# A change to a kernel

A Trainium2 kernel in Tile. Each change is traced through the code before it is run; then its result is given, and at the end why.

## The inputs

The reference program's inputs, by name, type and shape:

~~~text
x: float32 [6250, 256]
src: int32 [200000]
dst: int32 [200000]
L0_gnn_W: float32 [256, 256]
L0_gnn_b: float32 [256]
L0_mix_Wqkv: float32 [768, 256]
L0_mix_ln1_g: float32 [256]
L0_mix_ln1_b: float32 [256]
L0_mix_W1: float32 [256, 256]
L0_mix_b1: float32 [256]
L0_mix_W2: float32 [256, 256]
L0_mix_b2: float32 [256]
L0_mix_ln2_g: float32 [256]
L0_mix_ln2_b: float32 [256]
L0_ffn_gate_w: float32 [256, 8]
L0_ffn_gate_b: float32 [8]
L0_ffn_w1: float32 [8, 256, 1024]
L0_ffn_b1: float32 [8, 1024]
L0_ffn_w2: float32 [8, 1024, 256]
L0_ffn_b2: float32 [8, 256]
~~~

## The kernel

This version passes the check below. Parts that the changes do not touch are left out, as marked.

~~~python
from contextlib import ExitStack
import concourse.bass as bass
import concourse.tile as tile
from concourse import mybir
from concourse._compat import with_exitstack
F32 = mybir.dt.float32
BF16 = mybir.dt.bfloat16
I32 = mybir.dt.int32
U8 = mybir.dt.uint8
FR = mybir.dt.float32r
AF = mybir.ActivationFunctionType
OP = mybir.AluOpType
AX = mybir.AxisListType
PSUM = bass.MemoryType.PSUM
DRAM = bass.MemoryType.DRAM
P = 128
N_NODES = 6250
N_EDGES = 200000
D = 256
NB = 49
TAIL = N_NODES - (NB - 1) * P
NT = (N_EDGES + P - 1) // P
LAST = N_EDGES - (NT - 1) * P
NC = (NT + P - 1) // P
SE = 64
LP, LR = 125, 25
LN = 8
SN, ST = 112, 7
SW = 384
TRASH = 6400
AGR = TRASH + P
GTS = [t for t in range(NB - 1) if t % 8 in (1, 4, 7)]
DTS = [NB - 1] + [t for t in range(NB - 1) if t not in GTS]
ND = len(DTS)
GN = 2
NG = P // GN
HI = NB * GN
NDC = (ND + 3) // 4
LS = 5
NS = (NG + LS - 1) // LS
NGB = len(GTS)
EB = 34
NGT = NGB * EB
NGC = (NGT + P - 1) // P
IC = 64
GB = 8
LAG = 6
AHEAD = 4
SIDE = 1.25
NX = 6
ALONE = 9
FIRST = 0.465
ROW = 2 * D + 2
N_EXP = 8
DFF = 1024
CAP = 977
SLOTS = N_EXP * CAP
NCT = (CAP + P - 1) // P
EPS = 1e-5
MOST = 250
FAR = 1.0e6
@with_exitstack
def graph_block_kernel(
    ctx: ExitStack,
    tc: tile.TileContext,
    x, src, dst, gnn_w, gnn_b, wqkv_t, ln1_g, ln1_b, w1_t, b1_c, w2_t, b2, ln2_g, ln2_b,
    gate_w, gate_b, fw1, fb1_c, fw2, fb2, out,
):
    nc = tc.nc
    V = nc.vector
    def rows(t):
        return P if t < NB - 1 else TAIL
    def node_rows(ap, t0, n):
        r = rows(t0)
        return ap[t0 * P:t0 * P + n * r, :].rearrange("(t p) d -> p t d", p=r)
    fours = [(t, 4) for t in range(0, NB - 1, 4)] + [(NB - 1, 1)]
    twos = [(t, 2) for t in range(0, NB - 1, 2)] + [(NB - 1, 1)]
    const = ctx.enter_context(tc.tile_pool(name="const", bufs=1))
    keep = ctx.enter_context(tc.tile_pool(name="keep", bufs=1))
    dram = ctx.enter_context(tc.tile_pool(name="dram", bufs=1, space=DRAM))
    def iota(pool, shape, name, pattern, base=0, mult=0, dtype=F32):
        o = pool.tile(shape, dtype, name=name)
        nc.gpsimd.iota(o, pattern=pattern, base=base, channel_multiplier=mult,
                       allow_small_or_imprecise_dtypes=True)
        return o
    g_dram = dram.tile([N_NODES, 2 * D], F32, name="g_dram")
    agg = dram.tile([AGR, D], F32, name="agg")
    deg_dram = dram.tile([AGR, 1], F32, name="deg_dram")
    idx_dram = dram.tile([P, NGC * P], I32, name="idx_dram")
    q_dram = dram.tile([len(twos), P, 2, 2 * P], F32, name="q_dram")
    xbuf = dram.tile([SLOTS, ROW], F32, name="xbuf")
    big = ctx.enter_context(tc.tile_pool(name="big", bufs=1))
    main = ExitStack()
    lists = main.enter_context(tc.tile_pool(name="lists", bufs=1))
    rel = lists.tile([P, NGC * P], BF16, name="rel")
    hiT = lists.tile([P, 4 * NDC, NG], U8, name="hiT")
    loT = lists.tile([P, 4 * NDC, NG], U8, name="loT")
    tabs = {}
    def table(t):
        k = t // 8
        if k not in tabs:
            where = (3, 4, 5, 0, 1, 2, 6)[k]
            tabs[k] = big.tile([P, min(8, NB - 8 * k), 2 * D], FR, name="tab", tag=f"T{where}")
            if k == NB // 8:
                V.tensor_copy(tabs[k][:, 0, :].rearrange("p (h d) -> p h d", h=2),
                              zeros.unsqueeze(1).to_broadcast([P, 2, D]))
        return tabs[k], t - 8 * k
    def rows_of(t0, n):
        o, at = table(t0)
        return o[:rows(t0), at:at + n, :]
    def source(t):
        o, at = table(t)
        return o[:, at, :]
    xs_in = [big.tile([P, 16, D], F32, name="x_in", tag=f"T{k}") for k in range(3)]
    wpool = main.enter_context(tc.tile_pool(name="wts", bufs=1))
    mx = main.enter_context(tc.tile_pool(name="mx", bufs=1))
    mps = main.enter_context(tc.tile_pool(name="mmps", bufs=3, space=PSUM))
    early = ExitStack()
    raw = early.enter_context(tc.tile_pool(name="raw", bufs=1, side="right"))
    x_last = raw.tile([P, 1, D], F32, name="x_last")
    rwx = ExitStack()
    rw = rwx.enter_context(tc.tile_pool(name="raww", bufs=2, side="right"))
    rps = early.enter_context(tc.tile_pool(name="rawps", bufs=1, space=PSUM))
    kps = early.enter_context(tc.tile_pool(name="kvps", bufs=1, space=PSUM))
    LE = LR * SE
    dl = raw.tile([LP, LE], I32, name="dl")
# ... lines 127 to 129 left out
    def load_w(ap, o, name, pool=wpool):
        w = pool.tile([P, 2, o], F32, name=name)
        nc.sync.dma_start(w, ap.rearrange("(c p) o -> p c o", p=P))
        return w
    def x_in(t0, n):
        r = rows(t0)
        return x_last[:r] if t0 == NB - 1 else xs_in[t0 // 16][:r, t0 % 16:t0 % 16 + n, :]
    def load_x(t0, n):
        nc.sync.dma_start(x_in(t0, n), node_rows(x, t0, n))
# ... lines 139 to 143 left out
    nx = raw.tile([LP, 1], I32, name="nx")
# ... lines 145 to 148 left out
    identr = const.tile([P, P], FR, name="ident")
    ident = identr.bitcast(F32)
    V.tensor_scalar(identr, jp, 0.0, None, op0=OP.is_equal)
    upto = const.tile([P, P], F32, name="upto")
    V.tensor_scalar(upto, jp, 0.0, None, op0=OP.is_ge)
    ones = const.tile([P, P], F32, name="ones")
    V.memset(ones, 1.0)
    pid = iota(const, [P, NB], "pid", [[P, NB]], mult=1)
    valid = const.tile([P, NB], F32, name="valid")
    V.tensor_scalar(valid, pid, float(N_NODES) - 0.5, None, op0=OP.is_lt)
    iota8 = iota(const, [P, N_EXP], "iota8", [[1, N_EXP]])
    iota8p = const.tile([P, N_EXP], F32, name="iota8p")
    V.tensor_scalar(iota8p, iota8, float(N_EXP), None, op0=OP.add)
    rowb = iota(const, [P, P], "rowb", [[1, P]], dtype=BF16)
    hib = iota(const, [P, HI], "hib", [[1, HI]], dtype=BF16)
    nz = SLOTS // P
    blank = raw.tile([P, nz, 2], F32, name="blank")
    V.memset(blank[:, :, 0:1], 0.0)
    V.memset(blank[:, :, 1:2].bitcast(I32), int(FAR))
    zeros = raw.tile([P, D], F32, name="zeros")
    V.memset(zeros, 0.0)
    mv = raw.tile([P, NB, 2], F32, name="mv")
    rstd = keep.tile([P, NB], F32, name="rstd")
    nmr = keep.tile([P, NB], F32, name="nmr")
    dinv = keep.tile([P, NB], F32, name="dinv")
    kvb = keep.tile([P, 2, 132], F32, name="kvb")
    base = keep.tile([P, N_EXP], F32, name="base")
    V.memset(base, 0.0)
    mstat = keep.tile([P, 6, 2], F32, name="mstat")
    V.memset(mstat, 1.0)
    def rsqrt(pool, o, v, add, name, bufs=1):
        r, w = v.shape
        def t(k):
            return pool.tile([P, w], F32, name=f"rs_{k}{name}", tag=f"rs_{k}{name}", bufs=bufs)[:r]
        h, s, y = t("h"), t("s"), t("y")
        V.tensor_scalar(h, v, add, -0.5, op0=OP.add, op1=OP.mult)
        V.tensor_scalar(y.bitcast(I32), h.bitcast(I32), -0.5, float(0x5F3759DF - 2 ** 22 - 2 ** 30),
                        op0=OP.mult, op1=OP.add)
        for k in range(3):
            V.tensor_mul(s, y, y)
            V.tensor_mul(s, s, h)
            V.scalar_tensor_tensor(o if k == 2 else y, s, 1.5, y, op0=OP.add, op1=OP.mult)
    def bank():
        return mps.tile([P, 512], F32, name="mm", tag="mm")
    def pair(tag, bufs, name):
        return mx.tile([P, 2, D], F32, name=name, tag=tag, bufs=bufs)
    def turn(s, r, n):
        tp = bank().rearrange("p (c m) -> p c m", c=2)
        for c in range(2):
            for i in range(n):
                nc.tensor.transpose(tp[:, c, i * r:(i + 1) * r], s[:r, i, c * P:(c + 1) * P], ident[:r, :r])
        return tp
    oneb = raw.tile([P, 1], BF16, name="oneb")
    V.memset(oneb, 1.0)
    nodef = iota(raw, [P, LN, ST], "nodef", [[1, LN], [LN * SN, ST]], mult=LN)
    negn = raw.tile([P, LN, ST], F32, name="negn")
# ... lines 205 to 207 left out
    p16 = raw.tile([P, 1], F32, name="p16")
# ... lines 209 to 212 left out
    grp2 = raw.tile([P, ST], F32, name="grp2")
    V.tensor_scalar(grp2, grp, 0.0, None, op0=OP.is_ge)
    V.scalar_tensor_tensor(grp, grp, 15.5, grp2, op0=OP.is_lt, op1=OP.mult)
    nxt = raw.tile([P, P], F32, name="nxt")
    V.tensor_scalar(nxt, jp, -1.0, None, op0=OP.is_equal)
    wrap = raw.tile([P, P], F32, name="wrap")
    V.tensor_scalar(wrap, jp, float(P - 1), None, op0=OP.is_equal)
    sel0 = raw.tile([P, P], F32, name="sel0")
# ... lines 221 to 224 left out
    idx = raw.tile([P, NGC * P], I32, name="idx")
    nth = raw.tile([P, NGC], F32, name="nth")
    V.tensor_reduce(nth, past, AX.X, OP.add)
    rid = iota(raw, [P, NGC], "rid", [[P, NGC]], mult=1)
    goff = raw.tile([P, NGC], F32, name="goff")
    V.scalar_tensor_tensor(goff, nth, -float(EB), rid, op0=OP.mult, op1=OP.add)
    V.tensor_scalar(goff, goff, float(EB), float(P), op0=OP.add, op1=OP.mult)
    onward = raw.tile([P, NGB], F32, name="onward")
# ... lines 233 to 235 left out
    gone = raw.tile([P, NGC, NGB], F32, name="gone")
    V.tensor_tensor(gone, past, onward.unsqueeze(1).to_broadcast([P, NGC, NGB]), op=OP.mult)
    nfirst = raw.tile([P, NGC], F32, name="nfirst")
    V.tensor_reduce(nfirst, gone, AX.X, OP.add)
    def eights(v):
        return v[:, :NB - 1].rearrange("p (k s) -> p k s", s=8)
    def gathered_of(v):
        return eights(v)[:, :, 1:8:3]
    def dense_of(o, v):
        five = o[:, 1:ND].rearrange("p (k s) -> p k s", s=5)
        for c0, c1, at in ((0, 1, 0), (1, 3, 2), (3, 5, 5)):
            V.tensor_copy(five[:, :, c0:c1], eights(v)[:, :, at:at + c1 - c0])
        for c0, c1 in ((0, 1), (ND, 4 * NDC)):
            if c0 < c1:
                V.tensor_copy(o[:, c0:c1], v[:, NB - 1:NB].to_broadcast([P, c1 - c0]))
    pid_d = raw.tile([P, 4 * NDC], F32, name="pid_d")
    dense_of(pid_d, pid)
    gov = raw.tile([P, NGC], F32, name="gov")
    V.tensor_scalar(gov, rid, float(NGT) - 0.5, None, op0=OP.is_lt)
    pg = iota(raw, [P, NG], "pg", [[GN, NG]])
    sel2 = raw.tile([P, 2, 2, NG], F32, name="sel2")
    V.memset(sel2, 0.0)
    for b in range(2):
        V.tensor_scalar(sel2[:, b, b, :], pg, pid[:, 0:1], None, op0=OP.is_equal)
    hmask = raw.tile([P, 4, 32], F32, name="hmask")
    nc.gpsimd.iota(hmask, pattern=[[-32, 4], [0, 32]], base=0, channel_multiplier=1,
                   allow_small_or_imprecise_dtypes=True)
    hm2 = raw.tile([P, 4, 32], F32, name="hm2")
# ... lines 264 to 266 left out
    for i in range(3):
        xn = raw.tile([P, 2, D + 1], F32, name=f"xn{i}")
# ... lines 269 to 271 left out
    odd = raw.tile([P, 7], F32, name="odd")
    V.memset(odd, 0.0)
    def spread(ap, pool, name, n=D):
        w = pool.tile([P, n], F32, name=name)
        nc.sync.dma_start(w, bass.AP(tensor=ap.tensor, offset=ap.offset, ap=[[0, P], [1, n]]))
        return w
    def columns(ap, name):
        w = wpool.tile([P, 2], F32, name=name)
        nc.sync.dma_start(w, ap.rearrange("(c p) -> p c", p=P))
        return w
# ... lines 282 to 285 left out
    b1_s = wpool.tile([P, 2], F32, name="b1_s")
# ... lines 287 to 296 left out
    kx_ps = kps.tile([P, 2, 512], F32, name="kx_ps")
    cr_ps = rps.tile([P, 512], F32, name="cr_ps")
    sm_ps = cr_ps[:, 128:]
    one_by_one = (dst.rearrange("(n o) -> n o", o=1), src.rearrange("(n o) -> n o", o=1))
    begin = raw.tile([P, NB + 1], F32, name="begin")
    V.memset(begin[:, NB:], float(N_EDGES))
    normed_to = [0]
    def x_stats(t1):
        while normed_to[0] < t1:
            next(stats)
            yield
    def by_eights():
        for t0 in range(0, NB, 8):
            t1 = min(NB, t0 + 8)
            for t in range(t0, t1):
                r = rows(t)
                six = rw.tile([P, 6], F32, name="six", tag="six", bufs=2)
# ... lines 314 to 321 left out
    def row_weights():
        w = raw.tile([P, NB], F32, name="w", tag="w")
        V.tensor_mul(w, rstd, dinv)
        nb = raw.tile([P, NB], F32, name="nb", tag="nb")
        V.scalar_tensor_tensor(nb, mv[:, :, 0], -1.0, w, op0=OP.mult, op1=OP.mult)
        return w, nb
    def in_parts(t0, n, z):
        o = rows_of(t0, n)
        nc.scalar.copy(o[:, :, :D], z)
        yield
        V.tensor_tensor(o[:, :, D:], z, o[:, :, :D].bitcast(F32), op=OP.subtract)
    def graph_rows(t0, n, w, nb, xs, whole):
        r = rows(t0)
        for i in range(n):
            V.tensor_scalar(xs[:, i, :], xs[:, i, :], w[:r, t0 + i:t0 + i + 1], nb[:r, t0 + i:t0 + i + 1],
                            op0=OP.mult, op1=OP.add)
        if whole:
            nc.sync.dma_start(node_rows(agg, t0, n), xs)
        yield
        yield from in_parts(t0, n, xs)
        nc.sync.dma_start(node_rows(g_dram, t0, n), rows_of(t0, n).bitcast(F32))
        yield
    def all_of(g):
        for _ in g:
            pass
    found = {}
    idxs = []
    def sources(c):
        if c * IC < NGT:
            idxs.append(lists.tile([P, IC], I32, name="idxc", tag="idxc", bufs=2))
            nc.sync.dma_start(idxs[c], idx_dram[:, c * IC:(c + 1) * IC])
    def search():
        lastf = raw.tile([LP, LR], F32, name="lastf")
        V.tensor_copy(lastf, dl[:, SE - 1::SE])
        cuts = (0, 4, ST)
        sums2 = [rps.tile([P, 512], F32, name="et_ps", tag="et_ps", bufs=2) for _ in range(2)]
        for g in range(LR):
            lt = rw.tile([LP, SN * ST], BF16, name="lt", tag="lt", bufs=2)
# ... lines 360 to 365 left out
        before = big.tile([P, 16, D], F32, name="before", tag="T5")[0:1, :ST, :SN]
        for h, copy in enumerate((V.tensor_copy, nc.scalar.copy)):
            c0, c1 = cuts[h:h + 2]
            copy(before[:, c0:c1, :], sums2[h][0:1, :(c1 - c0) * SN].rearrange("p (k n) -> p k n", n=SN))
        yield
        for k in range(ST):
            nc.tensor.matmul(cr_ps[:SN, k:k + 1], before[:, k, :], ones[0:1, 0:1], start=True, stop=True)
        at0 = raw.tile([SN, ST], F32, name="at0")
        V.tensor_scalar(at0, cr_ps[:SN, :ST], float(SE), float(N_EDGES - SW), op0=OP.mult, op1=OP.min)
        at0i = raw.tile([SN, ST], I32, name="at0i")
        V.tensor_copy(at0i, at0)
        ers = []
        def window(k):
            er = rw.tile([SN, SW], I32, name="er", tag="er", bufs=4)
            nc.gpsimd.indirect_dma_start(
                out=er, out_offset=None, in_=one_by_one[0],
                in_offset=bass.IndirectOffsetOnAxis(ap=at0i[:, k:k + 1], axis=0))
            ers.append(er)
# ... lines 384 to 386 left out
        cnt = raw.tile([SN, LN, ST], F32, name="cnt")
        for k in range(0, ST, 2):
            for i in range(LN):
                jr = rw.tile([SN, SW], BF16, name="jr", tag="jr", bufs=1)
                V.tensor_scalar(jr, ers[k], nodef[:SN, i, k:k + 1], None, op0=OP.is_lt, op1=OP.add,
                                accum_out=cnt[:, i, k:k + 1])
                if k + 1 < ST:
                    ja = rw.tile([SN, SW], BF16, name="ja", tag="ja", bufs=1)
# ... lines 395 to 402 left out
        full = found["full"] = raw.tile([SN, ST], F32, name="full")
        V.tensor_scalar(full, at0, float(N_EDGES - SW) - 0.5, None, op0=OP.is_lt)
        V.scalar_tensor_tensor(full, cnt[:, LN - 1, :], float(SW) - 0.5, full, op0=OP.is_ge, op1=OP.mult)
        V.tensor_tensor(cnt, cnt, at0.unsqueeze(1).to_broadcast([SN, LN, ST]), op=OP.add)
        mask = raw.tile([SN, LN * ST, ST], F32, name="mask")
        V.tensor_tensor(mask, cnt.rearrange("p i k -> p (i k)").unsqueeze(2).to_broadcast([SN, LN * ST, ST]),
                        grp[:SN].unsqueeze(1).to_broadcast([SN, LN * ST, ST]), op=OP.mult)
        be_ps = cr_ps[:, 64:64 + NB]
        for i in range(LN):
            pick = rw.tile([P, P], F32, name="pick", tag="pick", bufs=1)
# ... lines 413 to 421 left out
        deg = found["deg"] = raw.tile([P, NB], F32, name="deg")
# ... lines 423 to 425 left out
    def edge_lists():
        fb_ps = sm_ps[:, 64:64 + NGB]
        nc.tensor.matmul(fb_ps, sel0, gathered_of(begin), start=True, stop=True)
        fb = raw.tile([P, NGB], F32, name="fb")
        V.tensor_copy(fb, fb_ps)
        begin_d = raw.tile([P, 4 * NDC], F32, name="begin_d")
        dense_of(begin_d, begin)
        fd = raw.tile([P, NGB], F32, name="fd")
        V.tensor_copy(fd[:, 0:1], fb[:, 0:1])
        V.tensor_tensor(fd[:, 1:], fb[:, 1:], fb[:, :NGB - 1], op=OP.subtract)
        V.tensor_tensor(past, past, fd.unsqueeze(1).to_broadcast([P, NGC, NGB]), op=OP.mult)
        gst = raw.tile([P, NGC], F32, name="gst")
        V.tensor_reduce(gst, past, AX.X, OP.add)
        V.tensor_add(gst, gst, goff)
        V.scalar_tensor_tensor(gov, gst, float(N_EDGES - P) + 0.5, gov, op0=OP.is_gt, op1=OP.mult)
        gsi = raw.tile([P, NGC], I32, name="gsi")
        V.tensor_scalar(gsi, gst, float(N_EDGES - P), None, op0=OP.min)
        picked = []
        for k, v in enumerate((begin_d, pid_d)):
# ... lines 445 to 447 left out
            t = raw.tile([P, 2 * NDC], F32, name=f"picked{k}")
# ... lines 449 to 451 left out
        ei = raw.tile([P, 2 * NDC], I32, name="ei")
        V.tensor_scalar(ei, first, float(N_EDGES - P), None, op0=OP.min)
        yield
        def fetch(tiles, at):
            for w, a in zip(tiles, one_by_one):
                nc.gpsimd.indirect_dma_start(out=w, out_offset=None, in_=a,
                                             in_offset=bass.IndirectOffsetOnAxis(ap=at, axis=0))
        got = {}
        def ask(c):
            if c < NGC:
                got[c] = [rw.tile([P, P], I32, name=o, tag=o) for o in ("gd", "gs")]
                fetch(got[c], gsi[:, c:c + 1])
            elif c < NGC + NDC:
                d = 2 * (c - NGC)
                got[c] = [rw.tile([P, 2, P], I32, name=o, tag=k) for o, k in (("wd", "lt"), ("ws", "ws"))]
                for h in range(2):
                    fetch([w[:, h, :] for w in got[c]], ei[:, d + h:d + h + 1])
        vend = found["vend"] = raw.tile([P, 2 * NDC], F32, name="vend")
# ... lines 470 to 474 left out
        for c in range(NGC):
            if c % 4 == 0:
                et = [rps.tile([P, 512], F32, name="et_ps", tag="et_ps", bufs=2) for _ in range(2)]
# ... lines 478 to 486 left out
            if c % 4 == 3 or c == NGC - 1:
                done = slice((c - c % 4) * P, (c + 1) * P)
                for o, e in zip((rel, idx), et):
                    nc.scalar.copy(o[:, done], e[:, :(c % 4 + 1) * P])
                nc.sync.dma_start(idx_dram[:, done], idx[:, done])
                if c == 3:
# ... lines 493 to 495 left out
        for c in range(NDC):
            wd, ws = got.pop(NGC + c)
            hs = rw.tile([P, 2, P], I32, name="hs", tag="hs")
# ... lines 499 to 501 left out
            vl = rw.tile([P, 2, P], F32, name="vl", tag="vl", bufs=1)
            V.tensor_scalar(vl, kf, 0.0, None, op0=OP.is_ge)
            V.scalar_tensor_tensor(vl, kf, float(GN), vl, op0=OP.is_lt, op1=OP.mult)
            V.tensor_copy(vend[:, 2 * c:2 * c + 2], vl[:, :, P - 1])
            yield
# ... lines 507 to 511 left out
            V.tensor_scalar(kf, kf, 200.0, None, op0=OP.add)
            lf = hs.bitcast(F32)
            V.tensor_copy(lf, ws)
            yield
            for v, o in ((kf, hiT), (lf, loT)):
                et_ps = rps.tile([P, 512], F32, name="et_ps", tag="et_ps", bufs=2)
                for h in range(2):
                    nc.tensor.transpose(et_ps[:, h * P:(h + 1) * P], v[:, h, :], ident)
                nc.scalar.copy(o[:, 4 * c:4 * c + 4, :].rearrange("p b g -> p (b g)"), et_ps[:, :2 * P])
            ask(NGC + c + 2)
            yield
        V.scalar_tensor_tensor(vend, first, float(N_EDGES - P) - 0.5, vend, op0=OP.is_lt, op1=OP.mult)
    def checked():
        hl = LE // 2
        for i, w in ((0, hl), (1, hl - 1)):
            sh = rw.tile([LP, hl], BF16, name="sh", tag="sh", bufs=1)
            V.tensor_tensor(sh[:, :w], dl[:, i * hl:i * hl + w], dl[:, i * hl + 1:i * hl + w + 1], op=OP.is_gt)
            if w < hl:
                V.tensor_tensor(sh[:, w:], dl[:, LE - 1:], nx, op=OP.is_gt)
            V.tensor_reduce(odd[:LP, 5 * i:5 * i + 1], sh, AX.X, OP.add)
            yield
        V.tensor_reduce(odd[:, 1:2], found["vend"], AX.X, OP.add)
        V.tensor_reduce(odd[:SN, 2:3], found["full"], AX.X, OP.add)
        V.tensor_reduce(odd[:, 3:4], gov, AX.X, OP.add)
        wide = raw.tile([1, NGB], F32, name="wide")
        V.tensor_tensor(wide.rearrange("p (k s) -> p k s", s=3), gathered_of(begin[:1, 1:]), gathered_of(begin[:1]),
                        op=OP.subtract)
        V.tensor_scalar(wide, wide, float(EB * P) + 0.5, None, op0=OP.is_gt)
        V.tensor_reduce(odd[:1, 4:5], wide, AX.X, OP.add)
        V.tensor_scalar(found["deg"], found["deg"], MOST + 0.5, None, op0=OP.is_gt)
        V.tensor_reduce(odd[:, 6:7], found["deg"], AX.X, OP.add)
        yield
    def first_chain():
        yield from search()
        yield from x_stats(NB)
        w, nb = row_weights()
        lists = edge_lists()
        live = True
        again = {}
        def load_again(k):
            if k < len(twos) and 40 <= twos[k][0] < NB - 1:
                t0, n = twos[k]
                again[t0] = pair("G", 3, "xr")
                nc.sync.dma_start(again[t0], node_rows(x, t0, n))
        for k, (t0, n) in enumerate(twos):
            load_again(k + 2)
            for _ in graph_rows(t0, n, w, nb, again.get(t0, x_in(t0, n)), False):
                yield
                if live:
                    live = next(lists, "end") != "end"
        if live:
            yield from lists
        V.tensor_add(lb_s, lb_s, b2_s)
        yield from checked()
    def blanks(t, n):
        r = min(P, SLOTS - t * P)
        slots = xbuf[t * P:t * P + n * r, :].rearrange("(t p) d -> p t d", p=r)
        for c in range(2):
            nc.sync.dma_start(slots[:, :, c * D:(c + 1) * D], zeros[:r].unsqueeze(1).to_broadcast([r, n, D]))
        nc.sync.dma_start(slots[:, :, 2 * D:], blank[:r, :n, :])
    def first_passes():
        NGR = len(twos)
        xts, xnts = {}, {}
        late = []
        def load(gi):
            if NX <= gi < NGR:
                t0, n = twos[gi]
                xts[gi] = pair("X", 3, "xt")
                nc.sync.dma_start(xts[gi][:rows(t0), :n, :], node_rows(x, t0, n))
        def normed(gi):
            t0, n = twos[gi]
            r = rows(t0)
            all_of(x_stats(t0 + n))
            xn = xns[gi % 3]
            for i in range(n):
                v = xts[gi][:r, i, :] if gi >= NX else x_in(t0 + i, 1)[:, 0, :]
                nc.scalar.activation(xn[:r, i, :D], v, AF.Identity,
                                     bias=nmr[:r, t0 + i:t0 + i + 1], scale=rstd[:r, t0 + i:t0 + i + 1])
            return xn
        def turned(gi, xn):
            t0, n = twos[gi]
            tp = turn(xn, rows(t0), n)
            xnts[gi] = pair("B", 3, "xnt")
            nc.scalar.copy(xnts[gi][:, :, :n * rows(t0)], tp[:, :, :n * rows(t0)])
        def outer(gi, ek):
            t0, n = twos[gi]
            r = rows(t0)
            for i in range(n):
                for g in range(2):
                    nc.tensor.matmul(kx_ps[:, g, :D + 1], ek[:r, i, g * P:(g + 1) * P], xns[gi % 3][:r, i, :],
                                     start=(t0 + i == 0), stop=(t0 + i == NB - 1))
        turned(0, normed(0))
        normed(1)
        yield
        for gi in range(NGR):
            t0, n = twos[gi]
            r = rows(t0)
            nn = n * r
            load(gi + 3)
            xnt = xnts.pop(gi)
            qp = bank().rearrange("p (c m) -> p c m", c=2)
            for g in range(2):
                for c in range(2):
                    nc.tensor.matmul(qp[:, g, :nn], wqkv_s[:, c, g * P:(g + 1) * P], xnt[:, c, :nn],
                                     start=(c == 0), stop=(c == 1))
            ex = pair("Q", 2, "ex")
            nc.scalar.activation(ex[:, :, :nn], qp[:, :, :nn], AF.Exp)
            re = pair("S", 2, "re")
            nc.scalar.activation(re[:, :, :nn], qp[:, :, :nn], AF.Relu)
            if gi + 1 < NGR:
                turned(gi + 1, xns[(gi + 1) % 3])
            yield
            V.scalar_tensor_tensor(ex[:, :, :nn], ex[:, :, :nn], 1.0, re[:, :, :nn], op0=OP.min, op1=OP.add)
            nc.sync.dma_start(q_dram[gi, :, :, :nn], ex[:, :, :nn])
            kp = bank().rearrange("p (t o) -> p t o", t=2)
            for i in range(n):
# ... lines 628 to 632 left out
            ek = rw.tile([P, 2, D], F32, name="ek", tag="ek", bufs=2)
# ... lines 634 to 646 left out
    def judged():
        odd_ps = sm_ps[:, 192:199]
        nc.tensor.matmul(odd_ps, ones, odd, start=True, stop=True)
        bad = raw.tile([1, 1], F32, name="bad")
        V.tensor_reduce(bad, odd_ps[:1], AX.X, OP.add)
        badi = raw.tile([1, 1], I32, name="badi")
        V.tensor_scalar(badi, bad, 0.5, None, op0=OP.is_gt)
        return badi
    order = [len(twos) - 1] + list(range(len(twos) - 1))
    round_x, round_q = {}, {}
    def load_round(k):
        if k < len(twos):
            gi = order[k]
            t0, n = twos[gi]
            r = rows(t0)
            round_x[gi] = pair("X", 3, "xt")
            nc.sync.dma_start(round_x[gi][:r, :n, :], node_rows(x, t0, n))
            round_q[gi] = pair("Q", 2, "q")
            nc.sync.dma_start(round_q[gi][:, :, :n * r], q_dram[gi, :, :, :n * r])
    with tc.manual_schedule():
        F, C = first_passes(), first_chain()
# ... lines 668 to 687 left out
        kx = pair("S", 2, "kx")
        nc.scalar.copy(kx, kx_ps[:, :, :D])
        kxt = pair("S", 2, "kxt").rearrange("p c (g m) -> p c g m", g=2)
        tp = bank()
        for g in range(2):
            V.tensor_scalar(kvb[:, g, 128:132], hmask[:, :, 0], kx_ps[:, g, D:D + 1], None, op0=OP.mult)
            for c in range(2):
                nc.tensor.transpose(tp[:, (2 * c + g) * P:(2 * c + g + 1) * P], kx[:, g, c * P:(c + 1) * P], ident)
        nc.scalar.copy(kxt.rearrange("p c g m -> p (c g m)"), tp)
        kv = bank()
        for g in range(2):
# ... lines 699 to 705 left out
    with tc.If(flag == 1):
        with tc.tile_pool(name="gp", bufs=1, side="right") as gp:
            def gbank(name, w=P):
                return rps.tile([P, 512], F32, name=name, tag="et_ps", bufs=2)[:, :w]
            di = gp.tile([P, NC, P], I32, name="di")
            si = gp.tile([P, NC, P], I32, name="si")
# ... lines 712 to 719 left out
            nc.sync.dma_start(agg[N_NODES:N_NODES + 2 * P, :].rearrange("(t p) d -> p t d", p=P),
                              zeros.unsqueeze(1).to_broadcast([P, 2, D]))
            nc.sync.dma_start(agg[N_NODES + 2 * P:AGR, :], zeros[:AGR - N_NODES - 2 * P, :])
            trash = gp.tile([P, 1], F32, name="trash")
            V.tensor_scalar(trash, pid[:, 0:1], float(TRASH), None, op0=OP.add)
            dc = gp.tile([P, P], F32, name="dc")
            sc = gp.tile([P, P], I32, name="sc")
            def turned(c):
                for s, o in ((di, dc), (si, sc)):
                    cf = gp.tile([P, P], F32, name="cf", tag="dg")
                    V.tensor_copy(cf, s[:, c, :])
                    ct_ps = gbank("ct_ps")
                    nc.tensor.transpose(ct_ps, cf, ident)
                    V.tensor_copy(o, ct_ps)
            def merged(i):
                cur = gp.tile([P, 1], F32, name="cur", tag="cur")
                V.tensor_copy(cur, dc[:, bass.ds(i, 1)])
                dg = gp.tile([P, P], F32, name="dg", tag="dg")
# ... lines 738 to 740 left out
                eq = gp.tile([P, P], F32, name="eq", tag="eq")
                V.tensor_scalar(eq, rp_, cur, None, op0=OP.is_equal)
                fore = gp.tile([P, P], F32, name="fore", tag="fore")
                V.scalar_tensor_tensor(fore, jp, 0.0, eq, op0=OP.is_lt, op1=OP.mult)
                rep = gp.tile([P, 1], F32, name="rep", tag="rep")
                V.tensor_reduce(rep, fore, AX.X, OP.add)
                V.tensor_scalar(rep, rep, 0.0, None, op0=OP.is_equal)
                to = gp.tile([P, 1], F32, name="to", tag="to")
                V.tensor_scalar(to, cur, trash, rep, op0=OP.subtract, op1=OP.mult)
                V.tensor_scalar(to, to, trash, None, op0=OP.add)
                toi = gp.tile([P, 1], I32, name="toi", tag="toi")
                V.tensor_copy(toi, to)
                return eq, toi
            nc.sync.dma_start(deg_dram.rearrange("(t p) o -> p (t o)", p=P), zeros[:, :AGR // P])
            for c in range(NC):
                turned(c)
                with tc.For_i(0, P, 1) as i:
                    eq, toi = merged(i)
                    ct = gp.tile([P, 1], F32, name="ct", tag="ct")
# ... lines 760 to 763 left out
            dg2 = gp.tile([P, AGR // P], F32, name="dg2")
# ... lines 765 to 767 left out
            for t0, n in twos:
                xs = gp.tile([P, 4, D], F32, name="xs", tag="xs")[:rows(t0), :n, :]
                nc.sync.dma_start(xs, node_rows(x, t0, n))
                all_of(graph_rows(t0, n, w, nb, xs, True))
            for c in range(NC):
                turned(c)
                with tc.For_i(0, P, 1) as i:
                    eq, toi = merged(i)
                    gi = gp.tile([P, 1], I32, name="gi", tag="gi")
                    V.tensor_copy(gi, sc[:, bass.ds(i, 1)])
                    g3 = gp.tile([P, 2 * D], FR, name="g3", tag="g3")
# ... lines 779 to 781 left out
                    eb = gp.tile([P, P], FR, name="eb", tag="eb")
# ... lines 783 to 786 left out
                    sm = gp.tile([P, D], F32, name="smg", tag="smg")
# ... lines 788 to 791 left out
            for t0, n in fours:
                xs = gp.tile([P, 4, D], F32, name="xs", tag="xs")[:rows(t0), :n, :]
                nc.sync.dma_start(xs, node_rows(agg, t0, n))
                all_of(in_parts(t0, n, xs))
            V.memset(rel, -1.0)
            V.memset(hiT, 255)
    early.close()
    def weights_of(e):
        w = big.tile([P, 2, 8 * D], F32, name="w_e", tag=f"T{e % 2}")
        w1e = w[:, 0, :].rearrange("p (c f) -> p c f", c=2)
        nc.sync.dma_start(w1e, fw1[e].rearrange("(c p) f -> p c f", p=P))
        w2e = w[:, 1, :].rearrange("p (f d) -> p f d", d=D)
        nc.sync.dma_start(w2e, fw2[e].rearrange("(c p) d -> p c d", p=P))
        return w1e, w2e
    with tc.tile_pool(name="ga", bufs=GB, side="right") as ga, \
            tc.tile_pool(name="de", bufs=2, side="right") as de, \
            tc.tile_pool(name="gaps", bufs=2, space=PSUM) as gps, \
            tc.tile_pool(name="deps", bufs=1, space=PSUM) as dps, \
            tc.tile_pool(name="bups", bufs=2, space=PSUM) as bps, \
            tc.tile_pool(name="rounds", bufs=2, side="right") as rd, \
            tc.manual_schedule():
        sums = {}
        there = set()
        scatters = []
        def put_sum(t, ps):
            gi = t // 2
            if gi not in sums:
                sums[gi] = pair("G", 3, "ag")
            V.tensor_reduce(sums[gi][:, t % 2, :], ps.rearrange("p (h d) -> p d h", h=2), AX.X, OP.add)
            there.add(t)
        def groups(p):
            return LS * p, min(NG, LS * (p + 1))
        def onehots(lists, p):
            o = []
            g0, g1 = groups(p)
            for name, row, w, t in (("lo", rowb, P, lists[0]), ("hi", hib, HI, lists[1])):
                one = de.tile([P, LS, w], BF16, name=name, tag=name, bufs=3)
                full = [P, g1 - g0, w // 2, 2]
                V.tensor_tensor(one[:, :g1 - g0, :].rearrange("p g (w t) -> p g w t", t=2),
                                row.rearrange("p (w t) -> p w t", t=2).unsqueeze(1).to_broadcast(full),
                                t[:, g0:g1, :].unsqueeze(2).to_broadcast(full), op=OP.is_equal)
                o.append(one)
            return o
        def twice(u):
            o = []
            for name, t in (("lo2", loT), ("hi2", hiT)):
                two = de.tile([P, NG, 2], BF16, name=name, tag=name)
                nc.scalar.copy(two, t[:, u, :].unsqueeze(2).to_broadcast([P, NG, 2]))
                o.append(two)
            return o
        def dense():
            mats, parts = {}, {}
            acc_ps = None
            CH = 7
            def share(p):
                return (p - 1) * NB // (NS - 1), p * NB // (NS - 1)
            def widened(u, c):
                if 0 <= u < ND and c * CH < NB:
                    o = parts[u, c] = de.tile([P, CH, P], FR, name="A_r", tag="A_r")
                    nc.scalar.copy(o, mats[u][:, :, c * CH:(c + 1) * CH].rearrange("p n s -> p s n"))
            steps = [(u, p) for u in range(ND) for p in range(NS)]
            twos_ = {0: twice(0)}
            made = {}
            def make(k):
                if k < len(steps):
                    u, p = steps[k]
                    made[k] = onehots(twos_[u], p)
                    if p == NS // 2 and u + 1 < ND:
                        twos_[u + 1] = twice(u + 1)
            make(0)
            make(1)
            yield
            for u in range(ND + 1):
                for p in range(NS):
                    k = u * NS + p
                    if u >= 1 and p >= 1:
                        if p == 1:
                            acc_ps = dps.tile([P, 2 * D], F32, name="ps_d", tag="ps_d")
                            nc.tensor.matmul(acc_ps, identr, source(DTS[u - 1]), start=True, stop=False)
                        for hi in range(*share(p)):
                            nc.tensor.matmul(acc_ps, parts[u - 1, hi // CH][:, hi % CH, :], source(hi),
                                             start=False, stop=(hi == NB - 1))
                    make(k + 2)
                    if u < ND and p == 0:
                        mats[u] = de.tile([P, P, NB], U8, name="A", tag="A")
                    if p >= 1:
                        for hi in range(*share(p)):
                            if hi and hi % CH == 0:
                                widened(u - 1, hi // CH + 1)
                    if u < ND:
                        lo, hi = made.pop(k)
                        g0, g1 = groups(p)
                        bp = bps.tile([P, 512], F32, name="bp", tag="bp")
                        for g in range(g1 - g0):
                            nc.tensor.matmul(bp[:, g * HI:(g + 1) * HI], lo[:, g, :], hi[:, g, :],
                                             start=(g == 0), stop=(g == g1 - g0 - 1))
                        nc.scalar.copy(mats[u][:, GN * g0:GN * g1, :].rearrange("p n s -> p (n s)"), bp[:, :(g1 - g0) * HI])
                    if p == NS - 1:
                        widened(u, 0)
                    if p == 0:
                        widened(u - 1, 1)
                    if u >= 1 and p == NS - 1:
                        put_sum(DTS[u - 1], acc_ps)
                    yield
        def gather():
            tiles, ohs = {}, {}
            ps = None
            for j in range(NGT + LAG):
                if j < NGT:
                    gt = tiles[j] = ga.tile([P, 2 * D], FR, name="gt", tag="gt")
                    nc.gpsimd.indirect_dma_start(
                        out=gt, out_offset=None, in_=g_dram,
                        in_offset=bass.IndirectOffsetOnAxis(ap=idxs[j // IC][:, j % IC:j % IC + 1], axis=0))
                    if j % IC == IC - 1:
                        sources(j // IC + 2)
                i = j - LAG
                m = i + AHEAD
                if 0 <= m < NGT and m % 2 == 0:
                    oh = ga.tile([P, 2, P], FR, name="oh", tag="oh", bufs=3)
                    V.tensor_tensor(oh, rowb.unsqueeze(1).to_broadcast([P, 2, P]),
                                    rel[:, m:m + 2].unsqueeze(2).to_broadcast([P, 2, P]), op=OP.is_equal)
                    ohs[m], ohs[m + 1] = oh[:, 0, :], oh[:, 1, :]
                if i >= 0:
                    k, e = divmod(i, EB)
                    t = GTS[k]
                    if e == 0:
                        ps = gps.tile([P, 2 * D], F32, name="ps", tag="ps")
                        nc.tensor.matmul(ps, identr, source(t), start=True, stop=False)
                    nc.tensor.matmul(ps, ohs.pop(i), tiles.pop(i), start=False, stop=(e == EB - 1))
                    if e == EB - 1:
                        put_sum(t, ps)
                yield
        def small(shape, name, bufs=2, dtype=F32):
            return rd.tile(shape, dtype, name=name, tag=name, bufs=bufs)
        def routing(batch, lgt, slots):
            tiles = [(gi, i) for gi in sorted(batch) for i in range(twos[gi][1])]
            m = len(tiles)
            t0 = twos[min(batch)][0]
            fullm = [P, m, N_EXP]
            def per_token(ap):
                return ap.unsqueeze(2).to_broadcast(fullm)
            def a3(name):
                return small([P, 5, N_EXP], name)[:, :m, :]
            def a2(name):
                return small([P, 5], name)[:, :m]
            lg = lgt[:, :m, :]
            red = a2("red")
            V.tensor_reduce(red, lg, AX.X, OP.max)
            pr = a3("pr")
            V.tensor_tensor(pr, lg, per_token(red), op=OP.subtract)
            yield
            nc.scalar.activation(pr, pr, AF.Exp)
            yield
            yield
            V.tensor_reduce(red, pr, AX.X, OP.add)
            V.reciprocal(red, red)
            V.tensor_tensor(pr, pr, per_token(red), op=OP.mult)
            top = a2("top")
            V.tensor_reduce(top, pr, AX.X, OP.max)
            V.tensor_tensor(pr, pr, per_token(top), op=OP.is_equal)
            V.scalar_tensor_tensor(pr, pr, -float(N_EXP), iota8p.unsqueeze(1).to_broadcast(fullm),
                                   op0=OP.mult, op1=OP.add)
            ei = a2("ei")
            V.tensor_reduce(ei, pr, AX.X, OP.min)
            oh = a3("ohr")
            V.tensor_tensor(oh, iota8.unsqueeze(1).to_broadcast(fullm), per_token(ei), op=OP.is_equal)
            V.tensor_tensor(oh, oh, per_token(valid[:, t0:t0 + m]), op=OP.mult)
            fore = small([P, 6, N_EXP], "fore")
            V.memset(fore[:, 0, :], 0.0)
            for b in range(m):
                V.tensor_add(fore[:, b + 1, :], fore[:, b, :], oh[:, b, :])
            yield
            yield
            pp = bank()
            nc.tensor.matmul(pp[:, :(m + 1) * N_EXP], ones, fore[:, :m + 1, :].rearrange("p t e -> p (t e)"),
                             start=True, stop=False)
            nc.tensor.matmul(pp[:, :m * N_EXP], upto, oh.rearrange("p t e -> p (t e)"), start=False, stop=True)
            yield
            run = a3("run")
            V.tensor_tensor(run, pp[:, :m * N_EXP].rearrange("p (t e) -> p t e", e=N_EXP),
                            base.unsqueeze(1).to_broadcast(fullm), op=OP.add)
            V.tensor_tensor(base, base, pp[:, m * N_EXP:(m + 1) * N_EXP], op=OP.add)
            V.tensor_mul(run, run, oh)
            pos = a2("pos")
            V.tensor_reduce(pos, run, AX.X, OP.add)
            kept = a2("kept")
            V.tensor_scalar(kept, pos, float(CAP), None, op0=OP.is_le)
            b = 0
            for gi in sorted(batch):
                n = twos[gi][1]
                V.tensor_tensor(slots[gi][:, :n, 2 * D], top[:, b:b + n], kept[:, b:b + n], op=OP.mult)
                b += n
            V.tensor_scalar(ei, ei, float(CAP), FAR - 1.0, op0=OP.mult, op1=OP.add)
            V.tensor_add(pos, pos, ei)
            put = small([P, 5], "put", dtype=I32)
            V.scalar_tensor_tensor(put[:, :m], kept, -FAR, pos, op0=OP.mult, op1=OP.add)
            if max(batch) < len(twos) - 1:
                for _ in range(3):
                    yield
            for b, (gi, i) in enumerate(tiles):
                r = rows(twos[gi][0])
                ins = nc.gpsimd.indirect_dma_start(
                    out=xbuf, out_offset=bass.IndirectOffsetOnAxis(ap=put[:r, b:b + 1], axis=0),
                    in_=slots[gi][:r, i, :], in_offset=None, bounds_check=SLOTS - 1, oob_is_err=False)
                tc.declare_no_dep(ins.ins, group="tokens", reason="each token has a slot of its own")
                tc.add_to_no_dep_group("tokens", ins.ins)
                yield
        def rounds():
            NGR = len(twos)
            xts, qs, ss, slots = round_x, round_q, {}, {}
            lgt = None
            lgt_h = rd.tile([P, N_EXP], F32, name="lgt_h", bufs=1)
            V.memset(lgt_h, 0.0)
            slot_h = rd.tile([P, 1, ROW], F32, name="slot_h", bufs=1)
            def of(gi):
                t0, n = twos[gi]
                return t0, n, rows(t0)
            def stats(s, r, n, at):
                for i in range(n):
                    six = small([P, 6], "six")
                    V.bn_stats(six[:r], s[:r, i, :])
                    V.bn_aggr(mstat[:r, at + i, :], six[:r])
            for k in range(-2, NGR):
                a = order[k + 2] if k + 2 < NGR else None
                b = order[k + 1] if 0 <= k + 1 < NGR else None
                c = order[k] if k >= 0 else None
                while c is not None and any(twos[c][0] + i not in there for i in range(twos[c][1])):
                    yield
                yield
# ... lines 1021 to 1026 left out
                if c is not None:
# ... lines 1028 to 1030 left out
                    agt = pair("B", 3, "agt")
                    nc.scalar.copy(agt[:, :, :cn * cr], tp[:, :, :cn * cr])
                yield
                def attend(i):
                    q = qs[a]
                    ap_ = bank()[:, :264].rearrange("p (g w) -> p g w", g=2)
                    for g in range(2):
                        nc.tensor.matmul(ap_[:ar, g, :], q[:, g, i * ar:(i + 1) * ar], kvb[:, g, :],
                                         start=True, stop=True)
                    return ap_
                def attended(i, ap_):
                    z = small([P, 2, 4], "z")
                    V.tensor_scalar(z[:ar], ap_[:ar, :, 128:132], 1e-6, None, op0=OP.add)
                    V.reciprocal(z[:ar], z[:ar])
                    u = ap_[:ar, :, 0:128].rearrange("p g (h m) -> p g h m", h=4)
                    V.tensor_tensor(u, u, z[:ar].unsqueeze(3).to_broadcast([ar, 2, 4, 32]), op=OP.mult)
                    V.tensor_add(ss[a][:ar, i, :].rearrange("p (g m) -> p g m", g=2),
                                 ss[a][:ar, i, :].rearrange("p (g m) -> p g m", g=2), ap_[:ar, :, 0:128])
# ... lines 1049 to 1065 left out
                if c is not None:
                    slot = slots[c] = (rd.tile([P, 2, ROW], F32, name="slot", tag="slot", bufs=3) if cn > 1
# ... lines 1068 to 1091 left out
                def norm(o, s, r, n, at):
                    for i in range(n):
                        nc.scalar.activation(o[:r, i, :], s[:r, i, :], AF.Identity, bias=nb[:r, at + i:at + i + 1],
                                             scale=rs[:r, at + i:at + i + 1])
# ... lines 1096 to 1112 left out
                if c is not None:
                    tp = turn(slot[:, :, :D], cr, cn)
                    xmt = pair("B", 3, "xmt")
                    nc.scalar.copy(xmt[:, :, :cn * cr], tp[:, :, :cn * cr])
                if a is not None:
                    V.tensor_mul(s[:ar, :an, :], s[:ar, :an, :],
                                 ln1_g_s[:ar].unsqueeze(1).to_broadcast([ar, an, D]))
                yield
                if a is not None:
# ... lines 1122 to 1129 left out
                if a is not None:
                    V.tensor_add(s[:ar, :an, :], s[:ar, :an, :], lb_s[:ar].unsqueeze(1).to_broadcast([ar, an, D]))
                if b is not None:
                    V.tensor_mul(ss[b][:br, :bn, :], ss[b][:br, :bn, :],
                                 ln2_g_s[:br].unsqueeze(1).to_broadcast([br, bn, D]))
                yield
                if c is not None:
# ... lines 1137 to 1149 left out
                if b is not None:
                    V.tensor_add(xts[b][:br, :bn, :], xts[b][:br, :bn, :],
                                 ln2_b_s[:br].unsqueeze(1).to_broadcast([br, bn, D]))
                    V.tensor_add(xts[b][:br, :bn, :], xts[b][:br, :bn, :], ss.pop(b)[:br, :bn, :])
                yield
# ... lines 1155 to 1161 left out
                if c is not None:
                    V.tensor_tensor(lgt[:cr, at:at + cn, :] if cn > 1 else lgt_h[:cr].unsqueeze(1),
                                    lp[:cr, :cn * N_EXP].rearrange("p (t e) -> p t e", e=N_EXP),
                                    gate_b_s[:cr].unsqueeze(1).to_broadcast([cr, cn, N_EXP]), op=OP.add)
                yield
                if a is not None:
# ... lines 1168 to 1170 left out
                if c is not None and cn > 1 and len(batch) >= 2:
                    yield from routing(batch, lgt, slots)
                    lgt = None
        G, Dn, S = gather(), dense(), rounds()
# ... lines 1175 to 1177 left out
        def step(name, gen):
            if alive[name]:
                try:
                    next(gen)
                except StopIteration:
                    alive[name] = False
        j = 0
        weights = []
        while any(alive.values()):
            step("g", G)
            while alive["d"] and done_d * (NGT + LAG) < n_dense * (j + 1):
                step("d", Dn)
                done_d += 1
            while alive["s"] and done_s < SIDE * (j + 1):
                step("s", S)
                done_s += 1
# ... lines 1194 to 1197 left out
    with tc.tile_pool(name="fw", bufs=2) as fw, tc.tile_pool(name="fc", bufs=1) as fc, \
            tc.tile_pool(name="fps", bufs=2, space=PSUM) as fps:
        counts = fc.tile([1, N_EXP], I32, name="counts")
        V.tensor_copy(counts, base[0:1, :])
        fb1_s = fc.tile([P, N_EXP * 8], F32, name="fb1_s")
        nc.scalar.dma_start(fb1_s, fb1_c)
        fb2_s = fc.tile([P, N_EXP, D], F32, name="fb2_s")
# ... lines 1205 to 1208 left out
        def size_of(i):
            return P if i < NCT - 1 else last
        def prepare(e):
            xe = big.tile([P, NCT, 2 * D], F32, name="xe", tag=f"T{2 + e % 2}")
            xm = fw.tile([P, NCT, 2], F32, name="xm", tag="xm")
# ... lines 1214 to 1223 left out
            who = fw.tile([P, NCT], I32, name="who", tag="who")
# ... lines 1225 to 1227 left out
            for i0 in range(0, NCT, 4):
                xet = fw.tile([P, 2, 512], F32, name="xet", tag="xet", bufs=4)
                tps = [fps.tile([P, 512], F32, name="tpf", tag="tpf") for c in range(2)]
# ... lines 1231 to 1236 left out
                for c in range(2):
                    nc.scalar.copy(xet[:, c, :nn], tps[c][:, :nn])
                xets.append(xet)
            return w1e, w2e, xe, xm, who, xets
        def group(e, have, i0, i1):
# ... lines 1242 to 1245 left out
            hm = big.tile([P, DFF // P, 512], F32, name="hm", tag=f"T{4 + len(hms) % 2}")
            hms.append(hm)
            for f in range(DFF // P):
                hp = fps.tile([P, 512], F32, name="hpf", tag="hpf", bufs=3)
# ... lines 1250 to 1254 left out
            for j in range(0, len(tiles), 2):
                pair = tiles[j:j + 2]
                y = fw.tile([P, 2, D], F32, name="y", tag="y")
                for k, (i, r) in enumerate(pair):
                    yp = fps.tile([P, D], F32, name="ypf", tag="ypf")
# ... lines 1260 to 1265 left out
                fin = fw.tile([P, 2, D], I32, name="fin", tag="fin")
                rep = fw.tile([P, 2, D], F32, name="rep", tag="rep")
                neg = fw.tile([P, 2, D], F32, name="neg", tag="neg")
# ... lines 1269 to 1294 left out
_INS = ["x", "src", "dst", "gnn_w", "gnn_b", "wqkv_t", "ln1_g", "ln1_b", "w1_t", "b1_c", "w2_t", "b2",
        "ln2_g", "ln2_b", "gate_w", "gate_b", "fw1", "fb1_c", "fw2", "fb2"]
def kernel(**inputs):
# ... lines 1298 to 1301 left out
    def given(name):
        return _np.asarray(inputs[name])
# ... lines 1304 to 1317 left out
    for name in _INS:
        a = _np.ascontiguousarray(arrays[name])
        sent[f"in_{name}"] = a
        args.append(nc.dram_tensor(f"in_{name}", a.shape, mybir.dt.from_np(a.dtype), kind="ExternalInput").ap())
    args.append(nc.dram_tensor("out_0", (N_NODES, D), F32, kind="ExternalOutput").ap())
# ... lines 1323 to 1327 left out
~~~

## The check

Each version is built for the chip and then run in the instruction-level simulator with its race detector on. The run must end, and the outputs must be finite and agree with the reference within bounds. A version can fail by a data race, a semaphore race, a deadlock, NaN or inf, wrong values, a read of memory that it has not written, or a refusal by the build. The simulator fills memory that was never written with NaN and refuses most reads of bytes that still belong to an earlier tile. Tile gives a tile its slot at its first write; tiles of one tag take their slots in the order in which the code first writes them, while other ready work may be reordered; a deadlock over slots is found when the kernel is built.

## Change 1, to the kernel above

~~~diff
--- before.py
+++ after.py
@@ -46,8 +46,8 @@
 GB = 8
 LAG = 6
 AHEAD = 4
-SIDE = 1.25
-NX = 6
+SIDE = 1.28
+NX = 18
 ALONE = 9
 FIRST = 0.465
 ROW = 2 * D + 2
@@ -566,8 +566,7 @@
     def blanks(t, n):
         r = min(P, SLOTS - t * P)
         slots = xbuf[t * P:t * P + n * r, :].rearrange("(t p) d -> p t d", p=r)
-        for c in range(2):
-            nc.sync.dma_start(slots[:, :, c * D:(c + 1) * D], zeros[:r].unsqueeze(1).to_broadcast([r, n, D]))
+        nc.sync.dma_start(slots[:, :, :D], zeros[:r].unsqueeze(1).to_broadcast([r, n, D]))
         nc.sync.dma_start(slots[:, :, 2 * D:], blank[:r, :n, :])
     def first_passes():
         NGR = len(twos)
@@ -848,7 +847,7 @@
             def widened(u, c):
                 if 0 <= u < ND and c * CH < NB:
                     o = parts[u, c] = de.tile([P, CH, P], FR, name="A_r", tag="A_r")
-                    nc.scalar.copy(o, mats[u][:, :, c * CH:(c + 1) * CH].rearrange("p n s -> p s n"))
+                    nc.scalar.copy(o, mats[u][:, c * CH:(c + 1) * CH, :])
             steps = [(u, p) for u in range(ND) for p in range(NS)]
             twos_ = {0: twice(0)}
             made = {}
@@ -873,7 +872,7 @@
                                              start=False, stop=(hi == NB - 1))
                     make(k + 2)
                     if u < ND and p == 0:
-                        mats[u] = de.tile([P, P, NB], U8, name="A", tag="A")
+                        mats[u] = de.tile([P, NB, P], U8, name="A", tag="A")
                     if p >= 1:
                         for hi in range(*share(p)):
                             if hi and hi % CH == 0:
@@ -885,7 +884,8 @@
                         for g in range(g1 - g0):
                             nc.tensor.matmul(bp[:, g * HI:(g + 1) * HI], lo[:, g, :], hi[:, g, :],
                                              start=(g == 0), stop=(g == g1 - g0 - 1))
-                        nc.scalar.copy(mats[u][:, GN * g0:GN * g1, :].rearrange("p n s -> p (n s)"), bp[:, :(g1 - g0) * HI])
+                        nc.scalar.copy(mats[u][:, :, GN * g0:GN * g1],
+                                       bp[:, :(g1 - g0) * HI].rearrange("p (n s) -> p s n", s=NB))
                     if p == NS - 1:
                         widened(u, 0)
                     if p == 0:
@@ -960,6 +960,7 @@
             V.memset(fore[:, 0, :], 0.0)
             for b in range(m):
                 V.tensor_add(fore[:, b + 1, :], fore[:, b, :], oh[:, b, :])
+            yield
             yield
             yield
             pp = bank()
~~~

### Trace

1. The hunks, in order.
 - `SIDE` 1.25 to 1.28: pacing of `rounds()` against `gather()`. `NX` 6 to 18: in `first_passes`, which pairs read `x_in` and which get a `pair("X", 3, "xt")` load.
 - `blanks`: the two-trip column loop becomes one DMA to `slots[:, :, :D]`. It touches DRAM tile `xbuf`, shape [SLOTS, ROW].
 - `widened`: reads `mats[u][:, c * CH:(c + 1) * CH, :]` without a rearrange.
 - `mats[u]`: [P, P, NB] becomes [P, NB, P], U8, tag A.
 - The copy out of `bp`: the source is rearranged and the destination is a slice of the last dim.
 - `routing`: one more `yield` before `pp = bank()`.

2. Does the new A layout keep its indices? `bp` holds (g1-g0)*98 columns, since HI = 49*2. Column g*98 + n*49 + s means group g, node n, source tile s. The rearrange `"p (n s) -> p s n", s=NB` gives n = 2(g1-g0), stride 49, and s stride 1. The destination is [P, 49, 10] for p=0 (groups 0..4, columns 0..9). A middle trip, p=6, has groups 30..34 and columns 60..69. The last, p=12, has groups 60..63 and columns 120..127, shape [P, 49, 8]. Element (s, n) lands at s*128+n, all 128 columns are covered, and the old copy wrote the same value to (n, s).

3. Does `widened` read the same values? Formerly it permuted `p n s -> p s n`; now [P, 7, 128] is already (s, n). Chunks c=0..6 cover 49. The matmul takes `parts[...][:, hi % CH, :]`, unchanged in shape [P,128]. The read of chunk 0 at `widened(u, 0)` follows the p=12 copy of the same step in code. Bytes per partition stay 128*49 = 6272, and U8 read and written by ScalarE in SBUF is as before. PSUM is only read, with a stride of 49 fp32; the PSUM notes of the Trainium skill slow matmuls for non-contiguous patterns but do not forbid an element-aligned strided ScalarE read. Layout closes.

4. `NX` = 18: is `x_in` there for gi 6..17? Those pairs are t = 12..35. `xs_in[0]` holds t 0..15, `xs_in[1]` 16..31 and `xs_in[2]` 32..47. `load` now starts at gi = 18, asked from `load(gi + 3)` at gi = 15, so `xts[18]` is created before `normed(18)` unless a hidden line normalises more than three pairs ahead. For gi < 18 `normed` takes `x_in(t0 + i, 1)[:, 0, :]`, with no `xts` key needed.

5. Does that prolong the x tiles past the reuse of their slots? `table` puts k=3 (t 24) in T0, k=4 (t 32) in T1 and k=5 (t 40) in T2. T0 now needs gi 0..7 normalised before the chain writes t=24, T1 needs gi 8..15 before t=32, and T2 needs gi 16..17 before t=40. Formerly only T0, through gi 5, was involved. If the order in code were broken, the ScalarE copy in `in_parts` would wait for a later ScalarE activation. The pacing of F against C stands in lines 668-687, which are left out. The chain first spends `LR` = 25 trips of search, windows and statistics before t=0, then 36 graph-row yields before t=24. It looks sufficient, but the printed lines do not prove it.

6. Do T0..T2 cause a wrong read in the chain itself? `load_again` covers t0 >= 40, so t 40..47 come from tag G, and `graph_rows` for t 32..39 reads `xs_in[2]` before k=5 takes T2. This is unchanged by the diff.

7. The extra `yield` and `SIDE`. `pp = bank()` and all later reads stay in the same generator order. The `order` loop only slows by one step per batch, about a dozen steps in all. `SIDE` adds 0.03*(612+6), about 18 steps, which covers that. The G tag with bufs=3 (`sums`) depends on rounds keeping up; the budget is not reduced.

8. `blanks`: which bytes lose their writer? Formerly c=0 wrote columns 0..255 and c=1 wrote 256..511, then 512..513 came from `blank`. Now columns 256..511 of every row have no blanking writer. ROW = 514.

9. Who else writes columns 256..511? The only printed scatter is the one in `routing`: `in_=slots[gi][:r, i, :]`, a full row of 514 columns for each token that keeps a slot. There are N_NODES = 6250 tokens and SLOTS = 8*977 = 7816 rows. At most 6250 rows can be filled, so at least 1566 rows keep columns 256..511 unwritten, on any input and any schedule. Dropped tokens go out of bounds through `FAR` and write nothing.

10. Does anything read those columns in empty rows? `prepare` makes `xe = big.tile([P, NCT, 2 * D], ...)` beside `xm` [P, NCT, 2]: 512 + 2 columns, exactly the split of ROW. The load is in omitted lines 1214-1223. The tile is fixed in size, NCT = 8 tiles of up to 128 rows, and takes both halves by its width. Could the load be limited by row to filled slots? `counts` exists, so whole tiles might be skipped, but a partly filled tile still has empty rows; the blanking of columns 0..255 and of the index `int(FAR)` shows that empty rows are read and then dropped.

11. Do the dropped rows make it harmless? The output scatter can discard row FAR, so the values never reach `out`. The unwritten data would still be read into `xe` and, in `group`, very probably added or scaled before the scatter. The check counts a read of unwritten memory as a failure by itself. `xbuf` is a fresh DRAM tile, so nothing older fills it in the simulator. The exact reader is in omitted lines, so a load that avoids the second half for empty rows cannot be excluded.

12. Weighing. The layout change closes through steps 2 and 3. The `NX` slot order is a possible hazard that printed lines leave open. The blanking gap is certain in its first half: 1566 or more rows without a writer for columns 256..511. The reader is strongly indicated by `xe`'s width. The forecast is a failure by a read of never-written memory in `xbuf`, with NaN in an intermediate as the neighbouring description and a pass only if omitted lines never touch that half of empty rows.

Verdict before the run: it reads memory that it has not written, or goes out of bounds (chance of passing: 30 in 100).

### Result

The version produced NaN or inf.

~~~text
NonfiniteError: xbuf_68 has 70912 nan elements, 36.06770833333333%
~~~

## Trying a fix

Steps 8 to 11 found it. The message names `xbuf`; 70912 is 277 * 256, that is, 277 rows lacking one half of `D` columns. The repair must blank columns 256..511 beforehand in `blanks`, since the rows left empty are known only after routing.

~~~diff
--- before.py
+++ after.py
@@ -567,5 +567,6 @@
         r = min(P, SLOTS - t * P)
         slots = xbuf[t * P:t * P + n * r, :].rearrange("(t p) d -> p t d", p=r)
-        nc.sync.dma_start(slots[:, :, :D], zeros[:r].unsqueeze(1).to_broadcast([r, n, D]))
+        for c in range(2):
+            nc.sync.dma_start(slots[:, :, c * D:(c + 1) * D], zeros[:r].unsqueeze(1).to_broadcast([r, n, D]))
         nc.sync.dma_start(slots[:, :, 2 * D:], blank[:r, :n, :])
     def first_passes():
~~~

Two column writes and the `blank` write cover all 514 columns before any scatter, so empty rows read as zeros. No tile grows, and the build had already accepted the slot order under `NX` = 18. What remains is a second fault that the stop at `xbuf` hid: wrong values from the new layout of `A`, whose indices steps 2 and 3 close, or a late race. Both look unlikely, so a pass is expected. Chance of passing: 92 in 100.

The patched version passed the check.

The run confirms that the restored write of columns 256..511 cures the fault in the simulator; the patched version was not run on a chip. It gives up the saved DMA per `blanks` call. "The repair must blank" is too strong: a load that skipped that half of the empty rows would avoid this read, provided that no later line read the bytes it left out; that was not tried. "before any scatter" rests on left-out calls. "empty rows read as zeros" holds for columns 0..512 only: `blank` writes `int(FAR)` into column 513. The layout, `NX`, `SIDE` and `yield` hunks were run only together.

## Why change 1 failed

The deciding rule comes from the check's text: memory that was never written holds NaN. By the printed code, a row that no token fills keeps what the blanking left there. In the kernel before the change the `c` = 1 trip protected these columns. What the rows would hold on a chip is not shown here. Whether their values stay in rows dropped at index `int(FAR)` depends on left-out lines, so harm there is unclear and not run.

The trace in hindsight. Steps 8 and 9 found the cause. The verdict missed only the kind of report: step 12 put a read of never-written memory first, and the check reported NaN, which that step named as the neighbouring description.

Steps 10 and 11 rested on left-out load lines, inferred from the width of `xe`. The message shows NaN in `xbuf`; its fraction gives 196608 elements, fewer than the 7816 · 514 of the whole buffer, which fits a read of a part of it. Step 5's open doubt about `NX` = 18 rested on the left-out pacing lines. The patched version keeps that value and passes, so the doubt is settled for the simulator.

To carry over. When a change drops part of a blanking write to a buffer, find the bytes that the later writes can leave unfilled, here the rows that no scatter fills, and check whether a later read spans them. In this simulator such a gap can be reported as NaN in the buffer.
